# A change to a kernel

A Trainium2 kernel in raw Bass. Each change is traced through the code before it is run; then its result is given, and at the end why.

## The inputs

From the reference program:

~~~python
kernel_name = 'mk_recurrent_d2_jaxref_r8_415e50'
~~~

The reference program's inputs, by name, type and shape:

~~~text
L0_attn_x: float32 [8, 512, 128]
L0_attn_Wg: float32 [128, 128]
L0_attn_bg: float32 [128]
L0_attn_Wv: float32 [128, 128]
L0_attn_bv: float32 [128]
L0_attn_Wd: float32 [128, 128]
L0_attn_bd: float32 [128]
L0_ffn_macro_w: float32 [128, 4]
L0_ffn_micro_w: float32 [4, 128, 2]
L0_ffn_gate_w: float32 [8, 128, 256]
L0_ffn_up_w: float32 [8, 128, 256]
L0_ffn_down_w: float32 [8, 256, 128]
L1_attn_Wq: float32 [128, 128]
L1_attn_bq: float32 [128]
L1_attn_Wk: float32 [128, 128]
L1_attn_bk: float32 [128]
L1_attn_Wv: float32 [128, 128]
L1_attn_bv: float32 [128]
L1_attn_Wo: float32 [128, 128]
L1_attn_bo: float32 [128]
L1_ffn_gate_w: float32 [8, 128]
L1_ffn_w1: float32 [8, 128, 128]
L1_ffn_w2: float32 [8, 128, 128]
L1_ffn_w3: float32 [8, 128, 128]
L1_ffn_w1s: float32 [1, 128, 128]
L1_ffn_w2s: float32 [1, 128, 128]
L1_ffn_w3s: float32 [1, 128, 128]
~~~

## The kernel

This version passes the check below. Parts that the changes do not touch are left out, as marked.

~~~python
import math
from contextlib import ExitStack
import concourse.bass as bass
from concourse import mybir
ALU = mybir.AluOpType
ACT = mybir.ActivationFunctionType
AX_X = mybir.AxisListType.X
F32 = mybir.dt.float32
I32 = mybir.dt.int32
U32 = mybir.dt.uint32
F32R = mybir.dt.float32r
P = 128
SEQS = 8
TPS = 4
SEQ = TPS * P
TILES = SEQS * TPS
HALVES = 2
HT = TILES // HALVES
HSEQ = SEQS // HALVES
GROUPS = 4
EPG = 2
F0 = 256
FT = HT + GROUPS - 1
SORTED = HALVES * FT
ROW = P + EPG
HC = EPG * F0 // P
E1 = 8
TOPK1 = 2
PAIRS = E1 // 2
W13 = 2 * E1 * P
W13S = W13 + 2 * P
UNITS = E1 + 1
SLOTS = 2 * UNITS
GU0 = EPG * F0
D0 = HC * P
NR = GROUPS + GROUPS * EPG
T_GY = (24, 30)
T_TURN = 28
PLACE_AT = 4
PLACE_BANKS = (7, 5)
BANKS = (0, 1, 7)
SCORE_BANKS = (6, 4, 4, 6)
SCORES_AT = (0, 2, 4, 4)
MASKED_AT = (1, 3, 5, 6)
FIRST_SCORES_AT = (5, 6, 7, 8)
FIRST_MASKED_AT = (6, 7, 8, 9)
RING = 3
LN_EPS = 1e-5
TOPK_EPS = 1e-9
ATT_EPS = 1e-6
MAGIC = float(1 << 23)
C_ID, C_LOWER, C_CAUSAL, C_ONES = (i * P for i in range(4))
C_FALL = C_CAUSAL + SEQ
C_TILE = C_FALL + E1
C_BEFORE = C_TILE + FT
CONSTS = C_BEFORE + E1 * E1
def gated_recurrent_moe_two_layers(
    nc, x, consts, router0, attn0_w, attn0_b, gate_up0, down0,
    attn1_w, attn1_b, wo1, bo1, w13, w2, out,
):
    ctx = ExitStack()
    with ctx:
        def sb(name, shape, dt=F32):
            return ctx.enter_context(nc.sbuf_tensor(name, shape, dt))
        def sem(name):
            return ctx.enter_context(nc.semaphore(name))
        sorted_rows = nc.dram_tensor("sorted_rows", [SORTED * P, ROW], F32, kind="Internal").ap()
        sorted_y = nc.dram_tensor("sorted_y", [SORTED * P, P], F32, kind="Internal").ap()
# ... lines 69 to 72 left out
        score_rows = nc.dram_tensor("score_rows", [2, TPS * E1, P], F32, kind="Internal").ap()
        ps = ctx.enter_context(nc.psum_tensor("ps", [P, 8, 512], F32))
        cst = sb("cst", [P, CONSTS])
        ident = cst[:, C_ID:C_ID + P]
# ... lines 77 to 139 left out
        qT = sb("qT", [P, SEQ])
        kT = sb("kT", [P, SEQ])
        vo = sb("vo", [P, 2, TPS, P + 1])
        lg = sb("lg", [P, TPS, E1])
        e1 = sb("e1", [P, TPS, E1])
        pr = sb("pr", [P, TPS, E1])
        ahead = sb("ahead", [P, TPS, E1, E1])
        rank = sb("rank", [P, TPS, E1])
        rm = sb("rm", [P, TPS])
        rs = sb("rs", [P, TPS])
        score = sb("score", [P, E1, TPS])
        scoreT = sb("scoreT", [TPS * E1, P])
        den = sb("den", [P, TPS])
        s1 = sb("s1", [P, TPS, P])
        gf = sb("gf", [P, SEQ])
        xc0_round = sb("xc0_round", [P, SEQ], F32R)
        xc0_rest = sb("xc0_rest", [P, SEQ], F32R)
        def in_one_place(earlier, last):
            def size(buffers):
                return sum(-(-4 * math.prod(shape[1:]) // 32) * 32 for _, shape, _ in buffers)
            short = max(map(size, earlier)) - size(last)
            if short > 0:
                last = last + [(last[0][0] + "_rest", [P, short // 4], F32)]
            old = []
            for buffers in earlier:
                with ExitStack() as place:
                    old += [place.enter_context(nc.sbuf_tensor(*b)) for b in buffers]
            new = [sb(*b) for b in last]
            return old + (new[:-1] if short > 0 else new)
        w0_raw, w0_rest = in_one_place([[("w0_raw", [P, GROUPS * 2 * GU0], F32)]], [("w0_rest", [P, GROUPS * 2 * GU0], F32R)])
        xnb0, at, w0_round = in_one_place(
            [[("xnb0", [P, HT, P], F32)], [("at", [P, TPS, SEQ], F32)]], [("w0_round", [P, GROUPS * 2 * GU0], F32R)])
# ... lines 172 to 178 left out
            [("w13_round", [P, W13S], F32R), ("of", [P, SEQ], F32)])
        h0, h0T, gu = in_one_place(
            [[("h0", [P, 2, 512], F32), ("h0T", [P, 2, 512], F32)]], [("gu", [P, RING, 2, SEQ], F32)])
        HALF_E = E1 // 2 * SEQ
        spread = ((sorted_sb[:, 0:FT, :].rearrange("p n c -> p (n c)")[:, 0:HALF_E], w0_raw[:, 0:HALF_E]),
                  (w0_raw[:, HALF_E:2 * HALF_E], w0d[:, 0:HALF_E]))
        names = """dummy_set warm consts_in attn0_in attn1_in experts0_in down0_in experts1_in zeroed zero_tile pool_const
            chain vars rstds normed turned xnT_ready routed lgT_ready lg_turned scored rows_ready
            counted placed tot_out slots_ready group_ready bias0_ready bias1_ready
            rec_mm rec_act rec_x rec_scan rec_turned rec_out fused fused_out
            w0_rounded w0_split f_turned f_xT f_xr f_gate f_up f_sg f_h f_hT f_hTs f_down f_y
            c_gy c_var c_rstd c_xn c_turned c_xT c_round c_rest w13_split c_q c_k c_relu c_expq c_qkT
            c_v c_lg c_lgm c_exp c_scores c_scoreT c_scoreT_out c_a c_at c_num c_s1
            m_gu m_free m_sg m_h m_y m_gf m_gfT m_of m_xo score_stored""".split()
        s = {n: sem(n) for n in names}
        x_in = [sem(f"x_in{q}") for q in range(SEQS)]
        sorted_in = [sem(f"sorted_in{h}") for h in range(HALVES)]
        y_stored = [sem(f"y_stored{h}") for h in range(HALVES)]
        spread_in = [sem(f"spread_in{i}") for i in range(2)]
        gathered = [sem(f"gathered{q}") for q in range(SEQS)]
        o_stored = sem("o_stored")
        def wait(eng, name, value):
            if not (isinstance(value, int) and value <= 0):
                eng.wait_ge(s[name] if isinstance(name, str) else name, value)
        FREE = 16
        scattered = [sem(f"scattered{h}") for h in range(HALVES)]
        def seq_of(tiles, q):
            return tiles[:, bass.ds(q * TPS, TPS), :]
        def tile_at(tiles, n):
            return tiles[:, bass.ds(n, 1), :].rearrange("p o c -> p (o c)")
        block = ctx.enter_context(nc.Block())
        @block.sync
        def _(sp):
            for q in range(SEQS):
                sp.dma_start(xa[:, TPS * q:TPS * (q + 1), :], x_t[q]).then_inc(x_in[q], 16)
                if q == 0:
                    sp.dma_start(cst[:, :], consts).then_inc(s["consts_in"], 16)
                    sp.dma_start(r0[:, :], router0).then_inc(s["consts_in"], 16)
            sp.dma_start(a0w[:, :], attn0_w).then_inc(s["attn0_in"], 16)
# ... lines 218 to 221 left out
            for to, src in ((a1w, attn1_w), (a1b, attn1_b), (wo, wo1), (bo, bo1)):
                sp.dma_start(to[:, :], src).then_inc(s["attn1_in"], 16)
            sp.dma_start(w0_raw[:, :], gate_up0).then_inc(s["experts0_in"], 16)
            sp.dma_start(w0d[:, :], down0).then_inc(s["down0_in"], 16)
# ... lines 226 to 232 left out
            def store_y(h):
                sp.wait_ge(s["f_y"], FT * (h + 1))
                n = slice(FT * h, FT * (h + 1))
                sp.dma_start(y_t[:, n, :], sorted_sb[:, n, 0:P]).then_inc(y_stored[h], 16)
            def store_scores(k):
                sp.wait_ge(s["c_scoreT_out"], k + 1)
                sp.dma_start(score_rows[k % 2], scoreT[:, :]).then_inc(s["score_stored"], 16)
                sp.wait_ge(s["score_stored"], 16 * (k + 1))
            def spread_scores(k, half):
                rows_of = score_rows[k % 2].rearrange("r p -> (r p)")[half * HALF_E:(half + 1) * HALF_E]
                sp.dma_start(spread[k % 2][half], rows_of.unsqueeze(0).broadcast_to([P, HALF_E])).then_inc(spread_in[half], 16)
            def store_out(j, part=slice(0, TPS)):
                sp.dma_start(out_t[j][:, part, :], xa[:, TPS * j + part.start:TPS * j + part.stop, :]).then_inc(o_stored, 16)
# ... lines 246 to 269 left out
        def _(pool):
            pool.memset(minus_half[:, :], -0.5).then_inc(s["pool_const"], 1)
            pool.memset(zero_rows[:, :], 0.0).then_inc(s["zero_tile"], 1)
            pool.memset(vo[:, :, :, P:P + 1], 1.0).then_inc(s["pool_const"], 1)
            pool.wait_ge(s["pool_const"], 2)
            for q in range(SEQS):
# ... lines 276 to 279 left out
            def scatter(tiles):
                for t in tiles:
                    pool.indirect_dma_start(
                        sorted_rows, bass.IndirectOffsetOnAxis(ap=slot[:, t:t + 1], axis=0),
                        rows[:, t, :], None).then_inc(scattered[t // HT], 16)
# ... lines 285 to 290 left out
            def gather(b, part=slice(0, TPS)):
                pool.wait_ge(y_stored[b // HSEQ], 16)
                for t in range(TPS * b + part.start, TPS * b + part.stop):
                    pool.indirect_dma_start(
                        ya[:, t, :], None, sorted_y[0:FT * P * (b // HSEQ + 1)],
                        bass.IndirectOffsetOnAxis(ap=slot[:, t:t + 1], axis=0)).then_inc(gathered[b], 16)
            def split_w13(p):
                c = slice(4 * P * p, min(4 * P * (p + 1), W13S))
                pool.tensor_copy(w13_round[:, c], w13_raw[:, c]).then_inc(s["w13_split"], 1)
                pool.wait_ge(s["w13_split"], 2 * p + 1)
                pool.tensor_tensor(w13_rest[:, c], w13_raw[:, c], w13_round[:, c].bitcast(F32),
                                   ALU.subtract).then_inc(s["w13_split"], 1)
            def normalised(k):
                pool.wait_ge(s["c_var"], k + 1)
                pool.tensor_tensor(rstd1[:, :], var1[:, :], minus_half[:, 0:TPS], ALU.pow).then_inc(s["c_rstd"], 1)
                pool.wait_ge(s["c_rstd"], k + 1)
                wait(pool, "c_turned", k)
                for t in range(TPS):
                    last = pool.tensor_scalar(xn1[:, t, :], xa[:, TPS * k + t, :], mv1[:, t, 0:1], rstd1[:, t:t + 1],
                                              ALU.subtract, ALU.mult)
                last.then_inc(s["c_xn"], 1)
            def rest_of(k):
                pool.wait_ge(s["c_round"], k + 1)
                wait(pool, "m_gu", SLOTS * (k - 1))
                pool.tensor_tensor(xc_rest[k % 2][:, :], xn1T[:, :], xc_round[k % 2][:, :].bitcast(F32),
                                   ALU.subtract).then_inc(s["c_rest"], 1)
            def query_or_key(k, i):
                pool.wait_ge(s["c_expq"], k + 1)
                wait(pool, "c_a", TPS * k)
                pool.tensor_tensor((qT, kT)[i][:, :], relu_qk[:, i, :], exp_qk[:, i, :], ALU.add).then_inc(s["c_qkT"], 1)
            def hidden1(j, e):
                pool.wait_ge(s["m_sg"], UNITS * j + e + 1)
                pool.wait_ge(s["m_free"], SLOTS * j + 2 * e + 2)
                pool.tensor_tensor(gu[:, e % RING, 1, :], gu[:, e % RING, 0, :], gu[:, e % RING, 1, :],
                                   ALU.mult).then_inc(s["m_h"], 1)
            def result1(j):
                pool.wait_ge(s["m_of"], j + 1)
                pool.tensor_tensor(seq_of(xa, j), of[:, :].rearrange("p (t d) -> p t d", d=P), seq_of(xa, j),
                                   ALU.add).then_inc(s["m_xo"], 1)
            pool.wait_ge(s["rec_turned"], SEQS)
            pool.wait_ge(s["rec_scan"], SEQS)
            pool.wait_ge(s["experts1_in"], 16 * 3)
            for p in range(PAIRS + 1):
                split_w13(p)
            gather(0)
            gather(1)
            normalised(0)
            rest_of(0)
            gather(2)
            normalised(1)
            query_or_key(0, 0)
            query_or_key(0, 1)
            gather(3)
            for j in range(SEQS):
                hidden1(j, 1)
                if j + 1 < SEQS:
                    query_or_key(j + 1, 0)
                hidden1(j, 2)
                if j + 1 < SEQS:
                    query_or_key(j + 1, 1)
                if j + 1 < SEQS:
                    rest_of(j + 1)
                hidden1(j, 3)
                if j + 2 < SEQS:
                    normalised(j + 2)
                hidden1(j, 4)
                if j > 0:
                    result1(j - 1)
                hidden1(j, 5)
                if j < HSEQ:
                    gather(HSEQ + j, slice(0, 2))
                hidden1(j, 6)
                if j < HSEQ:
                    gather(HSEQ + j, slice(2, 4))
                hidden1(j, 7)
                hidden1(j, 8)
        @block.scalar
        def _(act):
            act.wait_ge(s["dummy_set"], 1)
            nc.scalar.activation(dummy[:, 1:2], dummy[:, 0:1], ACT.Silu).then_inc(s["warm"], 1)
            def xnT_out(h, j):
                act.wait_ge(s["turned"], HSEQ * h + j + 1)
                q = HSEQ * h + j
                nc.scalar.copy(xnT[:, q * SEQ:(q + 1) * SEQ], ps[:, j, :]).then_inc(s["xnT_ready"], 1)
            def lgT_out(h, j):
                act.wait_ge(s["routed"], HSEQ * h + j + 1)
                if HSEQ * h + j >= 2:
                    act.wait_ge(s["lg_turned"], HSEQ * h + j - 1)
                nc.scalar.copy(lgT[:, j % 2, :], ps[0:NR, 4 + j % 2, :]).then_inc(s["lgT_ready"], 1)
            for h in range(HALVES):
                xnT_out(h, 0)
# ... lines 382 to 391 left out
                for j in range(HSEQ):
                    t = HT * h + TPS * j
                    nc.scalar.copy(rows[:, t:t + TPS, 0:P], xnb[h][:, TPS * j:TPS * (j + 1), :]).then_inc(s["rows_ready"], 1)
            act.wait_ge(s["bias0_ready"], 1)
            def rec_tanh(q, par):
                act.wait_ge(s["rec_mm"], q + 1)
                wait(act, "rec_scan", q - 1)
                nc.scalar.activation(tg[:, par, :], ps[:, 3 * par, :], ACT.Tanh, bias=a0bh[:, 0:1], scale=0.5)
                nc.scalar.activation(tv[:, par, :], ps[:, 3 * par + 1, :], ACT.Tanh, bias=a0b[:, 1:2])
                nc.scalar.activation(td[:, par, :], ps[:, 3 * par + 2, :], ACT.Tanh, bias=a0bh[:, 2:3],
                                     scale=0.5).then_inc(s["rec_act"], 1)
            def rec_out(q, par):
                act.wait_ge(s["rec_turned"], q + 1)
                nc.scalar.copy(seq_of(sT, q), ps[:, 6 + par, :].rearrange("p (t d) -> p t d", d=P)).then_inc(s["rec_out"], 1)
            def round_w0(g):
                c = slice(2 * GU0 * g, 2 * GU0 * (g + 1))
                nc.scalar.copy(w0_round[:, c], w0_raw[:, c]).then_inc(s["w0_rounded"], 1)
            def rec_pair(i):
                for par in range(2):
                    rec_tanh(2 * i + par, par)
                    rec_out(2 * i + par - 2, par)
# ... lines 413 to 423 left out
            def sxT_out(n, par):
                act.wait_ge(s["f_turned"], n + 1)
                nc.scalar.copy(sx_round[:, par, :], ps[:, 7, 0:P]).then_inc(s["f_xT"], 1)
            def gate_silu(n, par):
                act.wait_ge(s["f_gate"], n + 1)
                wait(act, "f_h", n - 1)
                nc.scalar.activation(sg0[:, par, :], ps[:, par, :], ACT.Silu).then_inc(s["f_sg"], 1)
            def h0T_late(n):
                act.wait_ge(s["f_hT"], n + 1)
                nc.scalar.copy(h0T[:, n % 2, :], ps[:, 4, :]).then_inc(s["f_hTs"], 1)
            def result_late(n):
                act.wait_ge(s["f_down"], n + 1)
                nc.scalar.copy(sorted_sb[:, n, 0:P], ps[:, 6, 0:P]).then_inc(s["f_y"], 1)
            def late_slot(n):
                gate_silu(n, n % 2)
                if n + 1 < SORTED:
                    sxT_out(n + 1, 1 - n % 2)
                if n > 0:
                    h0T_late(n - 1)
                if n > 1:
                    result_late(n - 2)
            def gy_silu(k):
                act.wait_ge(gathered[k], 16 * TPS)
                wait(act, "c_var", k)
                nc.scalar.activation(gy[:, :].rearrange("p (t d) -> p t d", d=P), seq_of(ya, k), ACT.Silu).then_inc(s["c_gy"], 1)
            def xn1T_out(k, bank):
                act.wait_ge(s["c_turned"], k + 1)
                wait(act, "c_k", k)
                wait(act, "c_rest", k)
                nc.scalar.copy(xn1T[:, :], ps[:, bank, :]).then_inc(s["c_xT"], 1)
            def round_of(k):
                act.wait_ge(s["c_xT"], k + 1)
                wait(act, "m_gu", SLOTS * (k - 1))
                nc.scalar.copy(xc_round[k % 2][:, :], xn1T[:, :]).then_inc(s["c_round"], 1)
            def relu(k, i, bank):
                act.wait_ge(s[("c_q", "c_k")[i]], k + 1)
                wait(act, "c_qkT", 2 * k)
                nc.scalar.activation(relu_qk[:, i, :], ps[:, bank, :], ACT.Relu, bias=a1b[:, i:i + 1])
                nc.scalar.activation(exp_qk[:, i, :], ps[:, bank, :], ACT.Relu, bias=a1bn[:, i:i + 1],
                                     scale=-1.0).then_inc(s["c_relu"], 1)
            def softmax_exp(k):
                act.wait_ge(s["c_lgm"], k + 1)
                nc.scalar.activation(e1[:, :, :], lg[:, :, :], ACT.Exp).then_inc(s["c_exp"], 1)
            def feature_exp(k):
                act.wait_ge(s["c_relu"], 2 * (k + 1))
                nc.scalar.activation(exp_qk[:, :, :], exp_qk[:, :, :], ACT.Exp, scale=-1.0).then_inc(s["c_expq"], 1)
            def scoreT_out(k, bank):
                act.wait_ge(s["c_scoreT"], k + 1)
                wait(act, "score_stored", 16 * k)
                nc.scalar.copy(scoreT[:, :], ps[0:TPS * E1, bank, 0:P]).then_inc(s["c_scoreT_out"], 1)
            def unit_silu(j, e):
                if e == 0:
                    act.wait_ge(s["m_gu"], SLOTS * j + 1)
                    wait(act, "m_h", E1 * (j - 1) + 6)
                    nc.scalar.activation(gu[:, 0, 0, :], ps[:, BANKS[0], :], ACT.Silu).then_inc(s["m_sg"], 1)
                else:
                    act.wait_ge(s["m_free"], SLOTS * j + 2 * e + 1)
                    nc.scalar.activation(gu[:, e % RING, 0, :], gu[:, e % RING, 0, :], ACT.Silu).then_inc(s["m_sg"], 1)
            def final_silu(j):
                act.wait_ge(s["m_y"], UNITS * (j + 1))
                wait(act, "m_gfT", j)
                nc.scalar.activation(gf[:, :], ps[:, 3, :], ACT.Silu).then_inc(s["m_gf"], 1)
            sxT_out(0, 0)
# ... lines 487 to 507 left out
            h0T_late(SORTED - 1)
            result_late(SORTED - 2)
            result_late(SORTED - 1)
            feature_exp(0)
            act.wait_ge(s["f_h"], SORTED)
            for j in range(SEQS):
                k = j + 1
                for u in range(SLOTS):
                    if u == 0:
                        unit_silu(j, 0)
                    if u % 2 and u > 2:
                        unit_silu(j, u // 2)
                    if u == 4 and j > 0:
                        final_silu(j - 1)
                    if j == 0:
                        if u == 1:
                            xn1T_out(1, 2)
                        if u == 4:
                            relu(1, 0, 2)
                        if u == 5:
                            relu(1, 1, 5)
                        if u == 6:
                            softmax_exp(1)
                            feature_exp(1)
                        if u == 12:
# ... lines 533 to 555 left out
        def _(pe):
            pe.wait_ge(s["consts_in"], 32)
            def turn_xn(h, j):
                pe.wait_ge(s["normed"], HSEQ * h + j + 1)
                for t in range(TPS):
                    last = pe.transpose(ps[:, j, t * P:(t + 1) * P], xnb[h][:, TPS * j + t, :], ident)
                last.then_inc(s["turned"], 1)
            def route(h, j):
                q = HSEQ * h + j
                pe.wait_ge(s["xnT_ready"], q + 1)
                if q >= 2:
                    pe.wait_ge(s["lgT_ready"], q - 1)
                pe.matmul(ps[0:NR, 4 + j % 2, :], r0[:, :], xnT[:, q * SEQ:(q + 1) * SEQ],
                          start=True, stop=True).then_inc(s["routed"], 1)
            def turn_logits(h, j):
                pe.wait_ge(s["lgT_ready"], HSEQ * h + j + 1)
                if h > 0 and j == 0:
                    pe.wait_ge(s["scored"], h)
                for t in range(TPS):
                    c = (TPS * j + t) * NR
                    last = pe.transpose(ps[:, 6, c:c + NR], lgT[:, j % 2, t * P:(t + 1) * P], ident[0:NR, 0:NR])
                last.then_inc(s["lg_turned"], 1)
            def place(h):
                pe.wait_ge(s["counted"], h + 1)
                bank = PLACE_BANKS[h]
                pe.matmul(ps[:, bank, 0:GROUPS], lower, cum[:, :, HT - 1], start=True, stop=True)
                pe.matmul(ps[:, bank, GROUPS:2 * GROUPS], ones, cum[:, :, HT - 1], start=True, stop=True).then_inc(s["placed"], 1)
# ... lines 583 to 602 left out
            def rec_project(q, par):
                wait(pe, "rec_act", q - 1)
                for i in range(3):
                    last = pe.matmul(ps[:, 3 * par + i, :], a0w[:, i * P:(i + 1) * P],
                                     xnT[:, bass.ds(q * SEQ, SEQ)], start=True, stop=True)
                last.then_inc(s["rec_mm"], 1)
            def rec_turn(q, par):
                pe.wait_ge(s["rec_scan"], q + 1)
                pe.wait_ge(s["rec_out"], FREE + q - 1)
                for t in range(TPS):
                    last = pe.transpose(ps[:, 6 + par, t * P:(t + 1) * P], scan[:, par, t * P:(t + 1) * P], ident)
                last.then_inc(s["rec_turned"], 1)
# ... lines 615 to 636 left out
            def group_of(reg):
                return pe.snap(reg, min_val=0, max_val=(GROUPS - 1) * D0)
            def in_parts(bank, par, c):
                pe.matmul(bank, sx_round[:, par, :], w0_round[:, c], start=True, stop=False)
                pe.matmul(bank, sx_rest[:, par, :], w0_round[:, c], start=False, stop=False)
                return pe.matmul(bank, sx_round[:, par, :], w0_rest[:, c], start=False, stop=True)
            def gate(n, par):
                g = group_of(at_hand[par])
                pe.wait_ge(s["f_xr"], n + 1)
                in_parts(ps[:, par, :], par, bass.ds(g * (2 * GU0 // D0), GU0)).then_inc(s["f_gate"], 1)
            def up(n, par):
                g = group_of(at_hand[par])
                in_parts(ps[:, 2 + par, :], par, bass.ds(g * (2 * GU0 // D0) + GU0, GU0)).then_inc(s["f_up"], 1)
            def down(n, par):
                g = group_of(behind[par])
                pe.wait_ge(s["f_hTs"], n + 1)
                wait(pe, "f_y", n)
                for c in range(HC):
                    last = pe.matmul(ps[:, 6, 0:P], h0T[:, par, c * P:(c + 1) * P],
                                     w0d[:, bass.ds(g + c * P, P)], start=(c == 0), stop=(c == HC - 1))
                last.then_inc(s["f_down"], 1)
            def turn_rows_late(n):
                pe.transpose(ps[:, 7, 0:P], sorted_sb[:, n, 0:P], ident).then_inc(s["f_turned"], 1)
            def turn_h0_late(n):
                pe.wait_ge(s["f_h"], n + 1)
                for c in range(HC):
                    last = pe.transpose(ps[:, 4, c * P:(c + 1) * P], h0[:, n % 2, c * P:(c + 1) * P], ident)
                last.then_inc(s["f_hT"], 1)
# ... lines 665 to 677 left out
            def turn_xn1(k, bank):
                pe.wait_ge(s["c_xn"], k + 1)
                for t in range(TPS):
                    last = pe.transpose(ps[:, bank, t * P:(t + 1) * P], xn1[:, t, :], ident)
                last.then_inc(s["c_turned"], 1)
            def values(k, pair, bank):
                pe.wait_ge(s["c_xT"], k + 1)
                for t in (2 * pair, 2 * pair + 1):
                    o = (t % 2) * (P + E1)
                    last = pe.matmul(ps[:, bank, o:o + P + E1], xn1T[:, t * P:(t + 1) * P], vg_w[:, :], start=True, stop=True)
                last.then_inc(s["c_v"], 1)
            def query(k, bank):
                pe.wait_ge(s["c_xT"], k + 1)
                pe.matmul(ps[:, bank, :], a1w[:, 0:P], xn1T[:, :], start=True, stop=True).then_inc(s["c_q"], 1)
            def key(k, bank):
                pe.matmul(ps[:, bank, :], a1w[:, P:2 * P], xn1T[:, :], start=True, stop=True).then_inc(s["c_k"], 1)
            def turn_scores(k, bank):
                pe.wait_ge(s["c_scores"], k + 1)
                pe.transpose(ps[0:TPS * E1, bank, 0:P], score[:, :, :].rearrange("p e t -> p (e t)"),
                             ident).then_inc(s["c_scoreT"], 1)
            def scores(j, sr):
                pe.matmul(ps[:, SCORE_BANKS[sr], 0:SEQ - sr * P], kT[:, sr * P:(sr + 1) * P], qT[:, sr * P:SEQ],
                          start=True, stop=True).then_inc(s["c_a"], 1)
            def attend(j):
                pe.wait_ge(s["c_at"], TPS * (j + 1))
                if j + 1 < SEQS:
                    pe.wait_ge(s["c_relu"], 2 * (j + 2))
                    if j > 0:
                        pe.wait_ge(s["c_scoreT_out"], j + 2)
                for c in range(TPS):
                    o = (c % 2) * (P + 1)
                    for sr in range(c + 1):
                        last = pe.matmul(ps[:, (2, 5)[c // 2], o:o + P + 1], at[:, sr, c * P:(c + 1) * P], vo[:, j % 2, sr, :],
                                         start=(sr == 0), stop=(sr == c))
                last.then_inc(s["c_num"], 1)
            def gate_up(j, u):
                e, part = divmod(u, 2)
                n = SLOTS * j + u
                if u == 0:
                    pe.wait_ge(s["c_rest"], j + 1)
                c = W13 + part * P if e == 0 else 4 * P * ((e - 1) // 2) + 2 * P * part + P * ((e - 1) % 2)
                c = slice(c, c + P)
                wait(pe, "m_free", n - RING + 1)
                bank = ps[:, BANKS[u % RING], :]
                par = j % 2
                pe.matmul(bank, w13_round[:, c], xc_round[par][:, :], start=True, stop=False)
                pe.matmul(bank, w13_round[:, c], xc_rest[par][:, :], start=False, stop=False)
                pe.matmul(bank, w13_rest[:, c], xc_round[par][:, :], start=False, stop=True).then_inc(s["m_gu"], 1)
            def unit_down(j, e):
                if e == 0:
                    wait(pe, "m_gf", j)
                    pe.wait_ge(s["m_free"], SLOTS * j + 2)
                else:
                    pe.wait_ge(s["m_h"], E1 * j + e)
                w = (e + E1) % UNITS
                pe.matmul(ps[:, 3, :], w2s[:, w * P:(w + 1) * P], gu[:, e % RING, 1, :],
                          start=(e == 0), stop=(e == E1)).then_inc(s["m_y"], 1)
            def turn_result(j, part=slice(0, TPS), bank=4):
                for t in range(part.start, part.stop):
                    last = pe.transpose(ps[:, bank, t * P:(t + 1) * P], gf[:, t * P:(t + 1) * P], ident)
                last.then_inc(s["m_gfT"], 1)
# ... lines 739 to 750 left out
            for n in range(1, SORTED):
# ... lines 752 to 764 left out
                if n == T_TURN + 2:
                    pe.wait_ge(s["c_lg"], 1)
                    values(0, 1, 5)
                if n == T_TURN + 3:
                    pe.wait_ge(s["c_lg"], 2)
                    query(0, 5)
                if n == T_TURN + 5:
                    pe.wait_ge(s["c_relu"], 1)
                    key(0, 5)
                if n == T_TURN + 7:
                    pe.wait_ge(s["c_relu"], 2)
                    turn_scores(0, 5)
            down(SORTED - 2, 0)
# ... lines 778 to 781 left out
            for j in range(SEQS):
                k = j + 1
                for u in range(SLOTS):
# ... lines 785 to 789 left out
                    if j == 0:
# ... lines 791 to 797 left out
                        if u == 4:
                            pe.wait_ge(s["c_lg"], 3)
                            key(1, 5)
                    for sr in range(TPS):
                        if u == (SCORES_AT if j > 0 else FIRST_SCORES_AT)[sr]:
                            if sr == 0:
                                pe.wait_ge(s["c_qkT"], 2 * (j + 1))
                                wait(pe, "c_at", TPS * j)
                                if j < SEQS - 1:
                                    pe.wait_ge(s["c_lg"], 2 * k + 2)
                                if 0 < j < SEQS - 1:
                                    pe.wait_ge(s["c_relu"], 2 * k + 1)
                            if sr == 2:
                                pe.wait_ge(s["c_at"], TPS * j + 2)
                            if sr == 3:
                                pe.wait_ge(s["c_at"], TPS * j + 1)
                            scores(j, sr)
                    if u == 5 and 0 < j < SEQS - 1:
                        turn_scores(k, 2)
                    if u == 7 and j > 0:
                        pe.wait_ge(s["m_gf"], j)
                        pe.wait_ge(s["c_at"], TPS * j + 3)
                        turn_result(j - 1)
                    if u == (8 if j > 0 else 10):
                        attend(j)
                    if u == 11 and j == 0:
                        turn_scores(1, 4)
                    if k + 1 < SEQS:
                        if u == 12:
                            turn_xn1(k + 1, 6)
                        if u == 13:
                            if j == 0:
                                pe.wait_ge(s["c_scoreT_out"], 2)
                            else:
                                pe.wait_ge(s["m_of"], j)
                            values(k + 1, 0, 4)
                            pe.wait_ge(s["c_s1"], j + 1)
                            values(k + 1, 1, 2)
                        if u == 14:
# ... lines 837 to 845 left out
        def _(dve):
            chain = [0]
            def link(ins):
                chain[0] += 1
                ins.then_inc(s["chain"], 1)
                dve.wait_ge(s["chain"], chain[0])
            nc.vector.memset(dummy[:, :], 0.0).then_inc(s["dummy_set"], 1)
            dve.sem_inc(s["rec_out"], FREE)
            def stats(q):
                tiles = range(TPS * q, TPS * (q + 1))
                dve.wait_ge(x_in[q], 16)
                for t in tiles:
                    last = nc.vector.bn_stats(st[:, t, :], xa[:, t, :])
                link(last)
                for t in tiles:
                    last = nc.vector.bn_aggr(mv[:, t, :], st[:, t, :])
                link(last)
                nc.vector.tensor_scalar(var[:, tiles.start:tiles.stop], mv[:, tiles.start:tiles.stop, 1], LN_EPS, None,
                                        ALU.add).then_inc(s["vars"], 1)
            def normalise(q):
                dve.wait_ge(s["rstds"], q + 1)
                for t in range(TPS * q, TPS * (q + 1)):
                    last = nc.vector.tensor_scalar(xnb[t // HT][:, t % HT, :], xa[:, t, :], mv[:, t, 0:1], rstd[:, t:t + 1],
                                                   ALU.subtract, ALU.mult)
                last.then_inc(s["normed"], 1)
# ... lines 871 to 888 left out
            def usable(h):
                link(nc.vector.tensor_tensor(usum[:, :, :], micro[:, :, :, 0], micro[:, :, :, 1], ALU.add))
                link(nc.vector.tensor_scalar(usum[:, :, :], usum[:, :, :], TOPK_EPS, None, ALU.add))
                link(nc.vector.reciprocal(usum[:, :, :], usum[:, :, :]))
                link(nc.vector.tensor_scalar(mfac[:, :], best[:, :], TOPK_EPS, None, ALU.add))
                link(nc.vector.reciprocal(mfac[:, :], mfac[:, :]))
                link(nc.vector.tensor_tensor(mfac[:, :], mfac[:, :], best[:, :], ALU.mult))
            def weights_of_groups(h):
                link(nc.vector.tensor_tensor(usum[:, :, :], usum[:, :, :],
                                             mfac[:, :].unsqueeze(2).broadcast_to(to_groups), ALU.mult))
                link(nc.vector.tensor_tensor(usum[:, :, :], usum[:, :, :], ohg[:, :, :], ALU.mult))
                link(nc.vector.tensor_tensor(uw[:, :, :, :], micro,
                                             usum[:, :, :].unsqueeze(3).broadcast_to([P, HT, GROUPS, EPG]), ALU.mult))
                nc.vector.tensor_reduce(rows[:, HT * h:HT * (h + 1), P:ROW], uw[:, :, :, :].rearrange("p t g e -> p t e g"),
                                        AX_X, ALU.add)
            def counts(h):
                dve.wait_ge(s["placed"], h + 1)
                nc.vector.tensor_copy(tot[:, :], ps[:, PLACE_BANKS[h], 0:2 * GROUPS]).then_inc(s["tot_out"], 1)
            def bases(h):
                dve.wait_ge(s["tot_out"], h + 1)
                link(nc.vector.tensor_scalar(ntile[:, :], tot[:, GROUPS:2 * GROUPS], 1.0 / P, (P / 2 - 0.5) / P,
                                             ALU.mult, ALU.add))
                link(nc.vector.tensor_scalar(ntile[:, :], ntile[:, :], MAGIC, MAGIC, ALU.add, ALU.subtract))
                link(nc.vector.tensor_tensor_scan(ends[:, :], ones[:, 0:GROUPS], ntile[:, :], 0.0, ALU.mult, ALU.add))
                link(nc.vector.tensor_tensor(base[:, :], ends[:, :], ntile[:, :], ALU.subtract))
                link(nc.vector.scalar_tensor_tensor(base[:, :], base[:, :], float(P), tot[:, 0:GROUPS], ALU.mult, ALU.add))
                link(nc.vector.tensor_scalar(base[:, :], base[:, :], float(h * FT * P - 1), None, ALU.add))
            def slots(h):
                link(nc.vector.tensor_tensor(where[:, :, :], cum[:, :, :],
                                             base[:, :].unsqueeze(2).broadcast_to([P, GROUPS, HT]), ALU.add))
                link(nc.vector.tensor_tensor(where[:, :, :], where[:, :, :], ohg[:, :, :].rearrange("p t g -> p g t"), ALU.mult))
                link(nc.vector.tensor_reduce(slot_f[:, :], where[:, :, :].rearrange("p g t -> p t g"), AX_X, ALU.add))
                nc.vector.tensor_copy(slot[:, HT * h:HT * (h + 1)], slot_f[:, :]).then_inc(s["slots_ready"], 1)
                link(nc.vector.tensor_tensor(past[0:1, :, :],
                                             cst[0:1, C_TILE:C_TILE + FT].unsqueeze(2).broadcast_to([1, FT, GROUPS - 1]),
                                             ends[0:1, 0:GROUPS - 1].unsqueeze(1).broadcast_to([1, FT, GROUPS - 1]), ALU.is_ge))
                link(nc.vector.tensor_reduce(group_f[:, :], past[0:1, :, :], AX_X, ALU.add))
                link(nc.vector.tensor_scalar(group_f[:, :], group_f[:, :], float(D0), None, ALU.mult))
                nc.vector.tensor_copy(group[:, FT * h:FT * (h + 1)], group_f[:, :]).then_inc(s["group_ready"], 1)
# ... lines 928 to 944 left out
            def rec_scan(q, par):
                dve.wait_ge(s["rec_act"], q + 1)
                nc.vector.tensor_scalar(td[:, par, :], td[:, par, :], 0.499, 0.5, ALU.mult, ALU.add).then_inc(s["rec_x"], 1)
                nc.vector.scalar_tensor_tensor(tg[:, par, :], tg[:, par, :], 1.0, tv[:, par, :],
                                               ALU.add, ALU.mult).then_inc(s["rec_x"], 1)
                dve.wait_ge(s["rec_x"], 2 * q + 2)
                wait(dve, "rec_turned", q - 1)
                nc.vector.tensor_tensor_scan(scan[:, par, :], td[:, par, :], tg[:, par, :], 0.0,
                                             ALU.mult, ALU.add).then_inc(s["rec_scan"], 1)
# ... lines 954 to 956 left out
            def rest_of_w0(g):
                dve.wait_ge(s["w0_rounded"], g + 1)
                c = slice(2 * GU0 * g, 2 * GU0 * (g + 1))
                nc.vector.tensor_tensor(w0_rest[:, c], w0_raw[:, c], w0_round[:, c].bitcast(F32),
                                        ALU.subtract).then_inc(s["w0_split"], 1)
# ... lines 962 to 965 left out
            def rest_of_rows(n, par):
                dve.wait_ge(s["f_xT"], n + 1)
                nc.vector.tensor_tensor(sx_rest[:, par, :], ps[:, 7, 0:P], sx_round[:, par, :].bitcast(F32),
                                        ALU.subtract).then_inc(s["f_xr"], 1)
            def hidden_late(n):
                par = n % 2
                dve.wait_ge(s["f_sg"], n + 1)
                wait(dve, "f_hT", n - 1)
                dve.wait_ge(s["f_up"], n + 1)
                for e in range(EPG):
                    c = slice(e * F0, (e + 1) * F0)
                    last = nc.vector.scalar_tensor_tensor(h0[:, par, c], sg0[:, par, c], sorted_sb[:, n, P + e:P + e + 1],
                                                          ps[:, 2 + par, c], ALU.mult, ALU.mult)
                last.then_inc(s["f_h"], 1)
            def late_slot(n):
                par = n % 2
                if n + 1 < SORTED:
                    rest_of_rows(n + 1, 1 - par)
                hidden_late(n)
            g3 = gy[:, :].rearrange("p (t d) -> p t d", d=P)
            def gated(k):
                dve.wait_ge(s["c_gy"], k + 1)
                link(nc.vector.tensor_tensor(g3, g3, seq_of(sT, k), ALU.mult))
            def added(k):
                link(nc.vector.scalar_tensor_tensor(seq_of(xa, k), g3, 0.5, seq_of(xa, k), ALU.mult, ALU.add))
            def stats1(k):
                for t in range(TPS):
                    last = nc.vector.bn_stats(st1[:, t, :], xa[:, TPS * k + t, :])
                link(last)
            def variances(k):
                wait(dve, "c_xn", k)
                for t in range(TPS):
                    last = nc.vector.bn_aggr(mv1[:, t, :], st1[:, t, :])
                link(last)
                nc.vector.tensor_scalar(var1[:, :], mv1[:, :, 1], LN_EPS, None, ALU.add).then_inc(s["c_var"], 1)
            def values_out(k, pair, bank):
                dve.wait_ge(s["c_v"], 2 * k + pair + 1)
                wait(dve, "c_num", k - 1)
                wait(dve, "c_exp", k)
                two = ps[:, bank, 0:2 * (P + E1)].rearrange("p (t c) -> p t c", c=P + E1)
                nc.vector.tensor_tensor(vo[:, k % 2, 2 * pair:2 * pair + 2, 0:P], two[:, :, 0:P],
                                        bv_wo[:, :].unsqueeze(1).broadcast_to([P, 2, P]), ALU.add)
                nc.vector.tensor_copy(lg[:, 2 * pair:2 * pair + 2, :], two[:, :, P:P + E1]).then_inc(s["c_lg"], 1)
            def below_max(k):
                dve.wait_ge(s["c_lg"], 2 * (k + 1))
                link(nc.vector.tensor_reduce(rm[:, :], lg[:, :, :], AX_X, ALU.max))
                nc.vector.tensor_tensor(lg[:, :, :], lg[:, :, :], rm[:, :].unsqueeze(2).broadcast_to([P, TPS, E1]),
                                        ALU.subtract).then_inc(s["c_lgm"], 1)
            def ranks(k):
                pairs = [P, TPS, E1, E1]
                dve.wait_ge(s["c_lgm"], k + 1)
                link(nc.vector.tensor_tensor(ahead[:, :, :, :], lg[:, :, :].unsqueeze(2).broadcast_to(pairs),
                                             lg[:, :, :].unsqueeze(3).broadcast_to(pairs), ALU.subtract))
                flat = ahead[:, :, :, :].rearrange("p t e o -> p t (e o)")
                before = cst[:, C_BEFORE:CONSTS].unsqueeze(1).broadcast_to([P, TPS, E1 * E1])
                link(nc.vector.tensor_tensor(flat, flat, before, ALU.is_gt))
                link(nc.vector.tensor_reduce(rank[:, :, :], ahead[:, :, :, :], AX_X, ALU.add))
            def scored(k):
                dve.wait_ge(s["c_exp"], k + 1)
                link(nc.vector.tensor_reduce(rs[:, :], e1[:, :, :], AX_X, ALU.add))
                link(nc.vector.reciprocal(rs[:, :], rs[:, :]))
                link(nc.vector.tensor_tensor(pr[:, :, :], e1[:, :, :], rs[:, :].unsqueeze(2).broadcast_to([P, TPS, E1]),
                                             ALU.mult))
                wait(dve, "c_scoreT", k)
                nc.vector.scalar_tensor_tensor(score[:, :, :].rearrange("p e t -> p t e"), rank[:, :, :], float(TOPK1),
                                               pr[:, :, :], ALU.is_lt, ALU.mult).then_inc(s["c_scores"], 1)
            dve.wait_ge(sorted_in[0], 16)
            rest_of_rows(0, 0)
# ... lines 1034 to 1054 left out
                    if n == T_GY[k] + 2 + 3 * k:
                        variances(k)
                if n == T_TURN + 1:
                    values_out(0, 0, 5)
                if n == T_TURN + 2:
                    values_out(0, 1, 5)
                    below_max(0)
                if n == T_TURN + 3:
                    ranks(0)
                if n == T_TURN + 5:
                    scored(0)
            def masked(j, sr):
                dve.wait_ge(s["c_a"], TPS * j + sr + 1)
                wait(dve, "c_num", j)
                w = SEQ - sr * P
                nc.vector.tensor_tensor(at[:, sr, sr * P:SEQ], ps[:, SCORE_BANKS[sr], 0:w], cst[:, C_CAUSAL:C_CAUSAL + w],
                                        ALU.mult).then_inc(s["c_at"], 1)
            def attention(j):
                dve.wait_ge(s["c_num"], j + 1)
                for i in range(2):
                    last = nc.vector.tensor_scalar(den[:, 2 * i:2 * i + 2],
                                                   ps[:, (2, 5)[i], 0:2 * (P + 1)].rearrange("p (t c) -> p t c", c=P + 1)[:, :, P],
                                                   ATT_EPS, None, ALU.add)
                link(last)
                link(nc.vector.reciprocal(den[:, :], den[:, :]))
            def attended(j, half):
                for c in (2 * half, 2 * half + 1):
                    o = (c % 2) * (P + 1)
                    last = nc.vector.scalar_tensor_tensor(s1[:, c, :], ps[:, (2, 5)[c // 2], o:o + P], den[:, c:c + 1], bo[:, :],
                                                          ALU.mult, ALU.add)
                if half:
                    last.then_inc(s["c_s1"], 1)
            def shared_hidden(j):
                dve.wait_ge(s["m_sg"], UNITS * j + 1)
                dve.wait_ge(s["m_gu"], SLOTS * j + 2)
                wait(dve, "m_y", UNITS * (j - 1) + 7)
                nc.vector.tensor_tensor(gu[:, 0, 1, :], gu[:, 0, 0, :], ps[:, BANKS[1], :], ALU.mult).then_inc(s["m_free"], 2)
            def scaled(j, u):
                e, part = divmod(u, 2)
                dve.wait_ge(s["m_gu"], SLOTS * j + u + 1)
                if part:
                    wait(dve, "m_y", UNITS * j + e - RING + 1)
                elif e != RING:
                    wait(dve, "m_h", E1 * j + e - RING if e > RING else E1 * (j - 1) + e + 6)
                if u in (2, E1 + 2):
                    dve.wait_ge(spread_in[u // (E1 + 2)], 16 * (j + 1))
                c = (e - 1) % (E1 // 2) * SEQ
                nc.vector.tensor_tensor(gu[:, e % RING, part, :], ps[:, BANKS[u % RING], :],
                                        spread[j % 2][(e - 1) // (E1 // 2)][:, c:c + SEQ], ALU.mult).then_inc(s["m_free"], 1)
            def final(j, i=None):
                c = slice(0, SEQ) if i is None else slice(2 * P * i, 2 * P * (i + 1))
                dve.wait_ge(s["m_gfT"], j + 1 + (i or 0))
                dve.wait_ge(s["c_s1"], j + 1)
                wait(dve, "m_xo", j)
                return nc.vector.tensor_tensor(of[:, c], ps[:, 6 if i else 4, c], s1[:, :, :].rearrange("p t d -> p (t d)")[:, c], ALU.mult)
            for j in range(SEQS):
# ... lines 1111 to 1160 left out
def kernel(**inputs):
# ... lines 1162 to 1175 left out
    def columns(*names):
        return np.stack([f[n] for n in names], axis=1)
# ... lines 1178 to 1185 left out
    arrays = {
# ... lines 1187 to 1196 left out
        "bo1": np.tile(f["L1_attn_bo"], (P, 1)),
# ... lines 1198 to 1202 left out
    for name, a in arrays.items():
        a = np.ascontiguousarray(a)
        named[f"in_{name}"] = a
        args.append(nc.dram_tensor(f"in_{name}", a.shape, mb.dt.from_np(a.dtype), kind="ExternalInput").ap())
    args.append(nc.dram_tensor("out_x", arrays["x"].shape, mb.dt.from_np(arrays["x"].dtype), kind="ExternalOutput").ap())
# ... lines 1208 to 1211 left out
~~~

## The check

Each version is built for the chip and then run in the instruction-level simulator with its race detector on. The run must end, and the outputs must be finite and agree with the reference within bounds. A version can fail by a data race, a semaphore race, a deadlock, NaN or inf, wrong values, a read of memory that it has not written, or a refusal by the build. The simulator fills memory that was never written with NaN and refuses most reads of bytes that still belong to an earlier tile.

## Change 1, to the kernel above

~~~diff
--- before.py
+++ after.py
@@ -39,11 +39,14 @@
 PLACE_AT = 4
 PLACE_BANKS = (7, 5)
 BANKS = (0, 1, 7)
-SCORE_BANKS = (6, 4, 4, 6)
-SCORES_AT = (0, 2, 4, 4)
-MASKED_AT = (1, 3, 5, 6)
-FIRST_SCORES_AT = (5, 6, 7, 8)
-FIRST_MASKED_AT = (6, 7, 8, 9)
+CHUNK = TPS // 2
+SCORE_BANKS = (6, 6, 4, 4)
+SCORES_AT = (0, 0, 2, 2)
+MASKED_AT = (1, 1, 3, 3)
+FIRST_SCORES_AT = (5, 5, 6, 6)
+FIRST_MASKED_AT = (6, 6, 7, 7)
+KEYS_AT, STATE_AT = 3, 6
+FIRST_KEYS_AT, FIRST_STATE_AT = 7, 9
 RING = 3
 LN_EPS = 1e-5
 TOPK_EPS = 1e-9
@@ -150,6 +153,8 @@
         score = sb("score", [P, E1, TPS])
         scoreT = sb("scoreT", [TPS * E1, P])
         den = sb("den", [P, TPS])
+        key_rows = sb("key_rows", [P, CHUNK, P])
+        state = sb("state", [P, P + 1])
         s1 = sb("s1", [P, TPS, P])
         gf = sb("gf", [P, SEQ])
         xc0_round = sb("xc0_round", [P, SEQ], F32R)
@@ -188,7 +193,7 @@
             rec_mm rec_act rec_x rec_scan rec_turned rec_out fused fused_out
             w0_rounded w0_split f_turned f_xT f_xr f_gate f_up f_sg f_h f_hT f_hTs f_down f_y
             c_gy c_var c_rstd c_xn c_turned c_xT c_round c_rest w13_split c_q c_k c_relu c_expq c_qkT
-            c_v c_lg c_lgm c_exp c_scores c_scoreT c_scoreT_out c_a c_at c_num c_s1
+            c_v c_lg c_lgm c_exp c_scores c_scoreT c_scoreT_out c_a c_at c_keys c_keys_out c_state c_state_out c_num c_s1
             m_gu m_free m_sg m_h m_y m_gf m_gfT m_of m_xo score_stored""".split()
         s = {n: sem(n) for n in names}
         x_in = [sem(f"x_in{q}") for q in range(SEQS)]
@@ -317,6 +322,7 @@
             def query_or_key(k, i):
                 pool.wait_ge(s["c_expq"], k + 1)
                 wait(pool, "c_a", TPS * k)
+                wait(pool, ("c_num", "c_keys")[i], k)
                 pool.tensor_tensor((qT, kT)[i][:, :], relu_qk[:, i, :], exp_qk[:, i, :], ALU.add).then_inc(s["c_qkT"], 1)
             def hidden1(j, e):
                 pool.wait_ge(s["m_sg"], UNITS * j + e + 1)
@@ -344,16 +350,16 @@
             for j in range(SEQS):
                 hidden1(j, 1)
                 if j + 1 < SEQS:
-                    query_or_key(j + 1, 0)
+                    query_or_key(j + 1, 1)
                 hidden1(j, 2)
-                if j + 1 < SEQS:
-                    query_or_key(j + 1, 1)
                 if j + 1 < SEQS:
                     rest_of(j + 1)
                 hidden1(j, 3)
                 if j + 2 < SEQS:
                     normalised(j + 2)
                 hidden1(j, 4)
+                if j + 1 < SEQS:
+                    query_or_key(j + 1, 0)
                 if j > 0:
                     result1(j - 1)
                 hidden1(j, 5)
@@ -471,6 +477,14 @@
                 act.wait_ge(s["c_scoreT"], k + 1)
                 wait(act, "score_stored", 16 * k)
                 nc.scalar.copy(scoreT[:, :], ps[0:TPS * E1, bank, 0:P]).then_inc(s["c_scoreT_out"], 1)
+            def keys_out(j):
+                act.wait_ge(s["c_keys"], j + 1)
+                wait(act, "c_state", j)
+                nc.scalar.copy(key_rows[:, :, :], ps[:, 5, 0:CHUNK * P].rearrange("p (t d) -> p t d", d=P)).then_inc(s["c_keys_out"], 1)
+            def state_out(j):
+                act.wait_ge(s["c_state"], j + 1)
+                wait(act, "c_num", j)
+                nc.scalar.copy(state[:, :], ps[:, 5, 0:P + 1]).then_inc(s["c_state_out"], 1)
             def unit_silu(j, e):
                 if e == 0:
                     act.wait_ge(s["m_gu"], SLOTS * j + 1)
@@ -517,6 +531,10 @@
                         unit_silu(j, 0)
                     if u % 2 and u > 2:
                         unit_silu(j, u // 2)
+                    if u == (KEYS_AT if j > 0 else FIRST_KEYS_AT):
+                        keys_out(j)
+                    if u == (STATE_AT if j > 0 else FIRST_STATE_AT):
+                        state_out(j)
                     if u == 4 and j > 0:
                         final_silu(j - 1)
                     if j == 0:
@@ -696,18 +714,33 @@
                 pe.transpose(ps[0:TPS * E1, bank, 0:P], score[:, :, :].rearrange("p e t -> p (e t)"),
                              ident).then_inc(s["c_scoreT"], 1)
             def scores(j, sr):
-                pe.matmul(ps[:, SCORE_BANKS[sr], 0:SEQ - sr * P], kT[:, sr * P:(sr + 1) * P], qT[:, sr * P:SEQ],
+                stop = (sr // CHUNK + 1) * CHUNK * P
+                o = sr % CHUNK * CHUNK * P
+                pe.matmul(ps[:, SCORE_BANKS[sr], o:o + stop - sr * P], kT[:, sr * P:(sr + 1) * P], qT[:, sr * P:stop],
                           start=True, stop=True).then_inc(s["c_a"], 1)
+            def turn_keys(j):
+                if j + 1 < SEQS:
+                    pe.wait_ge(s["c_relu"], 2 * (j + 2))
+                for t in range(CHUNK):
+                    last = pe.transpose(ps[:, 5, t * P:(t + 1) * P], kT[:, t * P:(t + 1) * P], ident)
+                last.then_inc(s["c_keys"], 1)
+            def sum_state(j):
+                pe.wait_ge(s["c_keys_out"], j + 1)
+                for t in range(CHUNK):
+                    last = pe.matmul(ps[:, 5, 0:P + 1], key_rows[:, t, :], vo[:, j % 2, t, :], start=(t == 0), stop=(t == CHUNK - 1))
+                last.then_inc(s["c_state"], 1)
             def attend(j):
                 pe.wait_ge(s["c_at"], TPS * (j + 1))
-                if j + 1 < SEQS:
-                    pe.wait_ge(s["c_relu"], 2 * (j + 2))
-                    if j > 0:
-                        pe.wait_ge(s["c_scoreT_out"], j + 2)
+                if 0 < j < SEQS - 1:
+                    pe.wait_ge(s["c_scoreT_out"], j + 2)
+                pe.wait_ge(s["c_state_out"], j + 1)
                 for c in range(TPS):
-                    o = (c % 2) * (P + 1)
-                    for sr in range(c + 1):
-                        last = pe.matmul(ps[:, (2, 5)[c // 2], o:o + P + 1], at[:, sr, c * P:(c + 1) * P], vo[:, j % 2, sr, :],
+                    o = (c % CHUNK) * (P + 1)
+                    to, first = ps[:, (2, 5)[c // CHUNK], o:o + P + 1], c // CHUNK * CHUNK
+                    if first > 0:
+                        pe.matmul(to, qT[:, c * P:(c + 1) * P], state[:, :], start=True, stop=False)
+                    for sr in range(first, c + 1):
+                        last = pe.matmul(to, at[:, sr, c * P:(c + 1) * P], vo[:, j % 2, sr, :],
                                          start=(sr == 0), stop=(sr == c))
                 last.then_inc(s["c_num"], 1)
             def gate_up(j, u):
@@ -807,16 +840,16 @@
                                     pe.wait_ge(s["c_lg"], 2 * k + 2)
                                 if 0 < j < SEQS - 1:
                                     pe.wait_ge(s["c_relu"], 2 * k + 1)
-                            if sr == 2:
-                                pe.wait_ge(s["c_at"], TPS * j + 2)
-                            if sr == 3:
-                                pe.wait_ge(s["c_at"], TPS * j + 1)
                             scores(j, sr)
+                    if u == (KEYS_AT if j > 0 else FIRST_KEYS_AT) - 1:
+                        turn_keys(j)
+                    if u == (STATE_AT if j > 0 else FIRST_STATE_AT) - 1:
+                        sum_state(j)
                     if u == 5 and 0 < j < SEQS - 1:
                         turn_scores(k, 2)
                     if u == 7 and j > 0:
                         pe.wait_ge(s["m_gf"], j)
-                        pe.wait_ge(s["c_at"], TPS * j + 3)
+                        pe.wait_ge(s["c_at"], TPS * (j + 1))
                         turn_result(j - 1)
                     if u == (8 if j > 0 else 10):
                         attend(j)
@@ -1064,11 +1097,12 @@
                 if n == T_TURN + 5:
                     scored(0)
             def masked(j, sr):
-                dve.wait_ge(s["c_a"], TPS * j + sr + 1)
+                dve.wait_ge(s["c_a"], TPS * j + (sr // CHUNK + 1) * CHUNK)
                 wait(dve, "c_num", j)
-                w = SEQ - sr * P
-                nc.vector.tensor_tensor(at[:, sr, sr * P:SEQ], ps[:, SCORE_BANKS[sr], 0:w], cst[:, C_CAUSAL:C_CAUSAL + w],
-                                        ALU.mult).then_inc(s["c_at"], 1)
+                w = (CHUNK - sr % CHUNK) * P
+                o = sr % CHUNK * CHUNK * P
+                nc.vector.tensor_tensor(at[:, sr, sr * P:sr * P + w], ps[:, SCORE_BANKS[sr], o:o + w],
+                                        cst[:, C_CAUSAL:C_CAUSAL + w], ALU.mult).then_inc(s["c_at"], 1)
             def attention(j):
                 dve.wait_ge(s["c_num"], j + 1)
                 for i in range(2):
~~~

### Trace

1. Hunks, in order.
   - Constants: CHUNK=2, SCORE_BANKS (6,6,4,4), new slots for scores, masks, keys and state.
   - SBUF: `key_rows` [128,2,128] and `state` [128,129].
   - Semaphores: `c_keys`, `c_keys_out`, `c_state`, `c_state_out`.
   - Pool: `query_or_key` gains a wait, the key comes first, and the query moves behind `hidden1(j,4)`.
   - ACT: `keys_out` and `state_out` read bank 5.
   - PE: `scores` narrows; `turn_keys` and `sum_state` write bank 5; `attend` adds a qT by state product and drops its c_relu wait.
   - PE loop: the c_at waits at sr 2 and 3 go; `turn_result` waits for all four masks.
   - DVE: `masked` has new widths, offsets and wait counts.

2. Do the score shapes agree? sr=0: stop=256, o=0, bank 6 columns 0:256. sr=1: stop=256, o=256, bank 6 columns 256:384, query columns 128:256. sr=2: stop=512, bank 4 columns 0:256. sr=3: bank 4 columns 256:384. `masked` gives w=256,128,256,128 and o=0,256,0,256. It writes at[0] 0:256, at[1] 128:256, at[2] 256:512, at[3] 384:512, always from the start of the causal table. `attend` reads (0,c0), (0,c1), (1,c1), (2,c2), (2,c3), (3,c3), and each is in a written range.

3. Two matmuls with `start=True` share bank 6. By the Trainium skill's PSUM page, the second clears the bank's bits but not its data. The sr=0 product is already complete and nothing adds to it, so its values stay.

4. Can DVE read bank 6 while PE writes sr=1? `masked(j,0)` waits for c_a >= 4j+2, both matmuls. For sr=2 and 3 it waits for 4j+4. For j=3 the values are 14, 14, 16, 16. PE adds nothing to either bank between these and the reads, so the removed c_at waits guarded a bank reuse inside one j that no longer exists.

5. The first write to bank 4 comes at u=2 for j>0 (u=6 for j=0), the slots where old sr=1 wrote it. `c_lg >= 2k+2` at sr=0 still covers values there. `turn_result` into bank 4 at u=7 now waits for c_at >= 4(j+1). At j=0, `turn_scores(1,4)` at u=11 follows `attend(0)`, which waited for c_at >= 4.

6. Is the algebra complete? `turn_keys` turns kT blocks 0 and 1 into [s,d]. `sum_state` computes key_rows.T @ vo, [d,129], with start at t=0 and stop at t=1. In `attend`, c=2 begins with qT.T @ state, start=True, then sr=2 with start=(2==0)=False and stop at sr=2. c=3 begins likewise, then sr=2,3. c=0 and c=1 start at sr=0. The c=3 start clears bank 5's bits after the c=2 group has closed. The ones column of vo gives the denominator its share. If the causal table's kept entries are 1, the sum is the same; its filling is left out.

7. Bank 5 inside one j: `turn_keys` increments c_keys on its last transpose; `keys_out` waits j+1; `sum_state` waits for c_keys_out >= j+1; `state_out` waits for c_state >= j+1; `attend` waits for c_state_out >= j+1. No PE write meets an ACT read. Buffer reuse: `keys_out(j)` waits for c_state >= j, so sum_state(j-1) has read key_rows. `state_out(j)` waits for c_num >= j, so attend(j-1) has read state. For j=0 both vanish and nothing earlier uses the buffers.

8. Bank 5 before `turn_keys`: for j<7 it waits for c_relu >= 2(j+2), which includes relu(j+1,1). At j=0: key(1,5) at PE u=4, relu(1,1,5) at ACT u=5, turn_keys at PE u=6, keys_out at ACT u=7. This also covers the wait removed from `attend`, since PE reaches turn_keys first.

9. At j=7 there is no c_relu wait and the values block with `c_s1` did not run at j=6. Can DVE still be reading attend(6)'s bank 5? For earlier j, PE stops for c_s1 >= j+1 at u=13, so DVE must issue `attended` before a scaled slot around 14, or those trips would hang. By j=7, u=1 the `gate_up` wait is m_free >= 127-2=125, near the end of trip 6's 126 increments. The skill's TensorE page calls the DVE queue strict FIFO, and each increment sits on the instruction. This holds provided trip 6 keeps that DVE placement; those calls are left out.

10. kT and qT now have later readers. Key: `wait(pool, "c_keys", k)` plus c_a >= 4k means scores(k-1) and turn_keys(k-1) have read kT. Query: c_num >= k means attend(k-1) has read qT. The tuple ("c_num","c_keys")[i] matches (qT,kT)[i]. PE needs c_qkT >= 2(j+1) and ACT's relu needs 2k, both whole pairs, so the swapped order changes no meaning. `scores` therefore sees both operands before `turn_keys` reads kT.

11. vo in `sum_state`: c_lg >= 2k+2 at scores(j) includes 2j+2; at j=7 the trip-6 wait for 16 covers it. `values_out(k)` waits for c_num >= k-1, and PE runs sum_state before attend, so the parity is not overwritten early.

12. Deadlock at j=0? Pool after hidden1(0,1) needs c_keys >= 1 and c_a >= 4, both from PE u=6. After hidden1(0,4) it needs c_num >= 1, from PE u=10. attend(0) needs ACT u=9, where unit_silu(0,4) needs m_free >= 9, scaled slot 8, which gate_up 8 feeds. DVE's masks come at u=6 and 7 and need PE u=5 and 6. No printed part of attend depends on hidden1(0,5).

13. Deadlock at j=3? PE turn_keys u=2, ACT keys_out u=3 after unit_silu(3,1) with m_free >= 57, PE sum_state u=5, ACT state_out u=6 after final_silu at u=4, attend u=8. Pool's query needs attend, and hidden1(3,5) follows. The open point is whether ACT issues relu(4,1) before keys_out(3). If it came later, turn_keys and keys_out would wait on each other. Those ACT lines are left out. Scores at u=0 already need relu(4,0), which suggests the pair sits near the trip boundary, but does not prove it.

14. Last trip: Pool makes no query or key; turn_keys(7), keys_out(7) and state_out(7) have partners in the unconditional loop tests, and attend(7) waits for c_state_out >= 8.

15. Legality: PE reads SBUF and writes PSUM; ACT reads PSUM and writes fp32 SBUF. Transpose outputs are 256 fp32 columns and state 129, inside one bank. Growth is 1024+516 bytes before padding; the total cannot be formed. Named semaphores become 89 and the printed others 25, below the 256 on the core, of which some are reserved.

16. Weighing: no printed line gives a fault. The riskiest new access is the reuse of bank 5 by `turn_keys`, closed by `c_relu >= 2(j+2)` and, at j=7, by the m_free count. The residue is the unseen ACT order for j>0. The forecast is that the version should pass.

Verdict before the run: it passes the check (chance of passing: 79 in 100).

### Result

The version passed the check. It also gave the right result on a Trainium2 chip.

## Why change 1 passed

A near version failed with a data race:

~~~text
RaceCondition: Single-core race (core 0)
WRITE(kT) without proper synchronization with prior op READ(kT) which is PE instruction #752, but this WRITE is only synchronized with PE instructions through #751.
Prior Instruction I-4448 :  PE Matmult wait:S[c_relu]>=4 out=[dt.float32@ps_set+2560:[[4096, 128], [1, 128]]] in=[dt.float32@cst_set:[[859, 128], [1, 128]], dt.float32@kT_set:[[512, 128], [1, 128]]] start_tensor_calc=True stop_tensor_calc=True is_transpose=True tile_size=(128, 128) tile_position=(0, 0) 
[cut]
~~~

From that version to this one:

~~~diff
--- before.py
+++ after.py
@@ -323,4 +323,5 @@
                 pool.wait_ge(s["c_expq"], k + 1)
                 wait(pool, "c_a", TPS * k)
+                wait(pool, ("c_num", "c_keys")[i], k)
                 pool.tensor_tensor((qT, kT)[i][:, :], relu_qk[:, i, :], exp_qk[:, i, :], ALU.add).then_inc(s["c_qkT"], 1)
             def hidden1(j, e):
@@ -350,8 +351,6 @@
                 hidden1(j, 1)
                 if j + 1 < SEQS:
-                    query_or_key(j + 1, 0)
+                    query_or_key(j + 1, 1)
                 hidden1(j, 2)
-                if j + 1 < SEQS:
-                    query_or_key(j + 1, 1)
                 if j + 1 < SEQS:
                     rest_of(j + 1)
@@ -360,4 +359,6 @@
                     normalised(j + 2)
                 hidden1(j, 4)
+                if j + 1 < SEQS:
+                    query_or_key(j + 1, 0)
                 if j > 0:
                     result1(j - 1)
~~~

The easiest break is Pool overwriting `kT` while PE still reads it. Before the change the scores were `kT`'s only printed readers, so `wait(pool, "c_a", TPS * k)` was enough. Now `turn_keys(k-1)` transposes `kT` after those scores, and `c_a` says nothing about it. `wait(pool, ("c_num", "c_keys")[i], k)` with i=1 closes this: `c_keys` reaches k on the last transpose of `turn_keys(k-1)`, and matmuls complete in order (TensorE page).

The near version lacks that line. Its message names a WRITE of `kT` against PE #752, a transpose that waits for `c_relu` >= 4 and writes at 2560. That is 2*(0+2) and bank 5 (5*512), so the first transpose of `turn_keys(0)`. The write is ordered only through #751, likely `scores(0, 3)`, whose increment makes `c_a` 4. The writer is likely `query_or_key(1, 1)`.

For `qT` the new reader is the state product in `attend`. The i=0 half of the line waits for `c_num` >= k; the message does not name that pair. The key now comes first, so it does not queue behind the query's wait for `attend`. The old order with the new waits is not run. The rule, that an overwrite by another engine needs a wait that covers the last reader, comes from the message and the code.

The trace in hindsight. The forecast was right. Step 10 decided it: it ties the key to `c_keys` and the query to `c_num`, each counting the newly added reader.

One false phrase, in step 9: "trip 6's 126 increments". Trip 6 gives 18 (2 from `shared_hidden`, 16 from `scaled`); 126 is the total after trips 0 to 6. The wait value 125 is right.

Steps 9 and 13 rested on left-out lines, and the causal table's filling in step 6 was left open. The pass shows no deadlock from the order of `relu` and `keys_out`, no race reported on bank 5 at j=7, and values within the bounds, in the simulator; the chip run also gave the right result.

To carry over. When a change adds a later reader of a buffer that another engine refills, as `turn_keys` does for `kT`, check that the refill waits on a semaphore whose count covers that reader, not only the earlier ones.
